# A change to a kernel

A Trainium2 kernel in Tile for eight cores. Each change is traced through the code before it is run; then its result is given, and at the end why.

## The inputs

From the reference program:

~~~python
kernel_name = 'mk_adaln_d1_jaxref_r8_b2aa2c'
~~~

The reference program's inputs, by name, type and shape, before any split over the cores:

~~~text
L0_attn_x: bfloat16 [32, 256, 128]
L0_attn_W_qkv: bfloat16 [3072, 128]
L0_attn_b_qkv: bfloat16 [3072]
L0_attn_W_o: bfloat16 [128, 1024]
L0_attn_b_o: bfloat16 [128]
L0_ffn_gate_weight: bfloat16 [32, 128]
L0_ffn_gate_bias: bfloat16 [32]
L0_ffn_w_gate: bfloat16 [32, 128, 64]
L0_ffn_w_up: bfloat16 [32, 128, 64]
L0_ffn_w_down: bfloat16 [32, 64, 128]
L0_ffn_shared_w_gate: bfloat16 [128, 64]
L0_ffn_shared_w_up: bfloat16 [128, 64]
L0_ffn_shared_w_down: bfloat16 [64, 128]
L0_ffn_anchor_w_gate: bfloat16 [16, 128, 32]
L0_ffn_anchor_w_up: bfloat16 [16, 128, 32]
L0_ffn_anchor_w_down: bfloat16 [16, 32, 128]
L0_c: bfloat16 [32, 128]
L0_wmod: bfloat16 [128, 768]
~~~

## The kernel

This version passes the check below. Lines that stand in the diff are not repeated here, as marked.

~~~python
from contextlib import ExitStack
from concourse import mybir
from concourse.kernels.custom_comms.mesh import tile_mesh_allgather_device
F32 = mybir.dt.float32
BF16 = mybir.dt.bfloat16
ACT = mybir.ActivationFunctionType
ALU = mybir.AluOpType
AX = mybir.AxisListType
NEG = -1.0e30
def input_shard_spec():
    ax = ("core_a", "core_b", "hbm")
    return {"L0_attn_x": (ax, None, None), "L0_c": (ax, None)}
def kernel(tc, ins, outs):
    nc = tc.nc
    x, out = ins["L0_attn_x"], outs[0]
    rg = [list(range(8))]
    V, A, G = nc.vector, nc.scalar, nc.gpsimd
    def mm(o, lhsT, rhs, start, stop):
        nc.tensor.matmul(o, lhsT=lhsT, rhs=rhs, start=start, stop=stop, skip_group_check=True)
    es = ExitStack()
    with es:
        cp = es.enter_context(tc.sbuf_pool(name="const", bufs=1))
        wk = es.enter_context(tc.sbuf_pool(name="work", bufs=2))
        pt = es.enter_context(tc.sbuf_pool(name="pt", bufs=4))
# ... lines 25 to 46 stand in the diff
        nc.sync.dma_start(out=borow[:], in_=ins["L0_attn_b_o"].rearrange("(o e) -> o e", o=1))
        gwn = ct([32, 128], BF16, "gwn")
        nc.sync.dma_start(out=gwn[:], in_=ins["L0_ffn_gate_weight"][:, :])
        gb16 = ct([128, 32], BF16, "gb16")
        nc.sync.dma_start(
# ... lines 52 to 66 stand in the diff
        V.memset(eps2[:], 1.1920929e-07)
        mhalf = ct([128, 4], F32, "mhalf")
        V.memset(mhalf[:], -0.5)
        maskM = ct([128, 4, 128], BF16, "maskM")
        G.memset(maskM[:], 0.0)
        G.affine_select(
            out=maskM[:], in_=maskM[:], pattern=[[0, 4], [1, 128]], compare_op=ALU.is_ge,
            fill=NEG, base=0, channel_multiplier=-1,
        )
        WqT = ct([128, 8, 128], BF16, "WqT")
        WkT = ct([128, 8, 128], BF16, "WkT")
# ... lines 78 to 84 stand in the diff
        bob = ct([1, 4, 128], BF16, "bob")
        dgb = ct([128, 4, 128], BF16, "dgb")
        gwT = ct([128, 32], BF16, "gwT")
        nT = ct([128, 1024], BF16, "nT")
        qes = ExitStack()
        qkp = qes.enter_context(tc.sbuf_pool(name="qkp", bufs=1))
        qT = qkp.tile([128, 8, 1024], BF16, name="qT")
        kT = qkp.tile([128, 8, 1024], BF16, name="kT")
        X1 = ct([128, 8, 128], F32, "X1")
        h2T = ct([128, 1024], BF16, "h2T")
        cwT = ct([48, 1024], BF16, "cwT")
        outS = ct([128, 8, 128], BF16, "outS")
        cwd = nc.dram_tensor("cwd", [48, 1024], BF16)
        wg = ct([128, 42 * 64], BF16, "wg")
# ... lines 99 to 131 stand in the diff
            sgn = ct([128, 2, 4], F32, "sgn")
            V.tensor_scalar(sgn[:], gv, 0.0, 2.0, ALU.is_ge, ALU.mult)
            V.tensor_scalar(sgn[:], sgn[:], -1.0, None, ALU.add)
            V.tensor_tensor(gc[:], gv, sgn[:], ALU.mult)
            V.scalar_tensor_tensor(gc[:], gc[:], 0.25, sgn[:], ALU.max, ALU.mult)
            dga = ct([128, 4, 128], BF16, "dga")
            for b in range(4):
                G.tensor_scalar(dga[:, b], ident[:], gc[:, 0, b:b + 1], 1.0, ALU.mult, ALU.mult)
            yield
            yield
            gp = mtile([128, 4, 128], F32)
            mm(gp[:], ones[:], dga[:], True, True)
            A.copy(gaB[:], gp[:])
            for b in range(4):
                G.tensor_scalar(dgb[:, b], ident[:], gc[:, 1, b:b + 1], 1.0, ALU.mult, ALU.mult)
            tp = mtile([128, 8, 128], BF16)
            for j in range(8):
                nc.tensor.transpose(tp[:, j], Won[:, j * 128:(j + 1) * 128], ident[:])
            woT = ct([128, 8, 128], BF16, "woT")
            A.copy(woT[:], tp[:])
            yield
            for b in range(4):
                G.tensor_tensor(WoTb[:, b], woT[:],
                                gaB[:, b].unsqueeze(1).to_broadcast([128, 8, 128]), ALU.mult)
                G.tensor_tensor(bob[:, b], borow[:], gaB[0:1, b], ALU.mult)
# ... lines 157 to 277 stand in the diff
            vc = (2 * g + par) * 256
            t0 = b * 256
            mm(vp[:], ones[0:1, :], bv[:, vc:vc + 256].unsqueeze(1).to_broadcast([1, 2, 256]), True, False)
            for k in range(2):
                mm(vp[:, k], nT[:, t0 + k * 128:t0 + k * 128 + 128], wvf[:, vc:vc + 256], False, True)
            st_[u]["vp"] = vp
        def vscale(u):
            d = st_[u]
            r = pt.tile([128, 8], F32, name="r")
            V.reciprocal(r[:], d["sm"][:])
            Vs = pt.tile([128, 8, 64], BF16, name="Vs")
            V.tensor_tensor(Vs[:], d["vp"][:].rearrange("p k (i d) -> p (k i) d", d=64),
                            r[:].unsqueeze(2).to_broadcast([128, 8, 64]), ALU.mult)
            d["Vs"] = Vs
        zts = {}
        def zstep(u, ih, eng):
            b, g, _ = units[u]
            if b not in zts:
                zts[b] = wk.tile([128, 8, 256], BF16, name="zT")
            zp = mtile([128, 2, 256], F32)
            for par, uu in ((0, u - 1), (1, u)):
                P = slice(par * 64, par * 64 + 64)
                d = st_[uu]
                for j in range(2):
                    i = 2 * ih + j
                    mm(zp[P, j], d["Vs"][:, i], d["P0"][:, i], j == 0, False)
                    mm(zp[P, j, 128:256], d["Vs"][:, 4 + i], d["P1"][:, i], False, True)
            j0 = 4 * g + 2 * ih
            if eng is A:
                A.copy(zts[b][:, j0:j0 + 2], zp[:])
            else:
                V.tensor_copy(zts[b][:, j0:j0 + 2], zp[:])
        def outproj(b):
            zT = zts[b]
            yp = mtile([128, 2, 128], F32)
            for k in range(2):
# ... lines 314 to 320 stand in the diff
            st = wk.tile([128, 2, 6], F32, name="st2")
            mv = wk.tile([128, 2, 2], F32, name="mv2")
            for k in range(2):
                V.bn_stats(st[:, k], src[:, k])
                V.bn_aggr(mv[:, k], st[:, k])
            rs = wk.tile([128, 2], F32, name="rs2")
            G.tensor_scalar(rs[:], mv[:, :, 1], 1e-5, 1.0, ALU.add, ALU.mult)
            G.tensor_tensor(rs[:], rs[:], mhalf[:, 0:2], ALU.pow)
            xh = wk.tile([128, 2, 128], BF16, name="xh2")
            for k in range(2):
                G.tensor_scalar(xh[:, k], src[:, k], mv[:, k, 0:1], rs[:, k:k + 1],
                                ALU.subtract, ALU.mult)
            yield
# ... lines 334 to 340 stand in the diff
            lp = mtile([128, 4, 32], F32)
            for k in range(4):
                mm(lp[:, k], h2T[:, t0 + k * 128:t0 + (k + 1) * 128], gwT[:], k == 0, True)
            s = wk.tile([128, 4, 32], F32, name="s")
            if hb == 0:
                A.activation(s[:], lp[:], ACT.Exp, scale=-1.0)
                V.tensor_scalar(s[:], s[:], 1.0, None, ALU.add)
                V.reciprocal(s[:], s[:])
            else:
                A.activation(s[:], lp[:], ACT.Tanh, scale=0.5)
                V.tensor_scalar(s[:], s[:], 0.5, 0.5, ALU.mult, ALU.add)
            yield
            scb = wk.tile([128, 4, 4, 8], F32, name="scb")
            scf = scb[:].rearrange("p k a b -> p k (a b)")
            V.tensor_tensor(scf, s[:], gb16[:].unsqueeze(1).to_broadcast([128, 4, 32]), ALU.add)
            m8 = wk.tile([128, 4, 4, 8], F32, name="m8")
            for k in range(4):
                for a in range(4):
                    V.max(m8[:, k, a], scb[:, k, a])
            gs = wk.tile([128, 4, 8], F32, name="gs")
            G.memset(gs[:], NEG)
            V.tensor_tensor(gs[:, :, 0:4], m8[:, :, :, 0], m8[:, :, :, 1], ALU.add)
            gm = wk.tile([128, 4, 8], F32, name="gm")
            for k in range(4):
                V.max(gm[:, k], gs[:, k])
            yield
            pen = wk.tile([128, 4, 4], F32, name="pen")
            V.tensor_tensor(pen[:], gs[:, :, 0:4], gm[:, :, 1:2].to_broadcast([128, 4, 4]), ALU.is_ge)
            V.tensor_scalar(pen[:], pen[:], -1.0, 1.0e30, ALU.add, ALU.mult)
            msk = wk.tile([128, 4, 4, 8], F32, name="msk")
            mskf = msk[:].rearrange("p k a b -> p k (a b)")
            V.tensor_tensor(
                msk[:].rearrange("p k a b -> p (k a) b"), scb[:].rearrange("p k a b -> p (k a) b"),
                pen[:].rearrange("p k a -> p (k a)").unsqueeze(2).to_broadcast([128, 16, 8]), ALU.add)
            t8 = wk.tile([128, 4, 8], F32, name="t8")
            for k in range(4):
                V.max(t8[:, k], mskf[:, k])
            w = wk.tile([128, 4, 32], F32, name="w")
            V.tensor_tensor(w[:], mskf, t8[:, :, 5:6].to_broadcast([128, 4, 32]), ALU.is_ge)
            V.tensor_tensor(w[:], w[:], s[:], ALU.mult)
            ws = wk.tile([128, 4], F32, name="ws")
            V.tensor_reduce(ws[:], w[:], AX.X, ALU.add)
            yield
            V.tensor_scalar(ws[:], ws[:], 1e-20, 5.0, ALU.add, ALU.mult)
            V.reciprocal(ws[:], ws[:])
            cw = wk.tile([128, 4, 48], BF16, name="cw")
            V.tensor_tensor(cw[:, :, 0:32], w[:], ws[:].unsqueeze(2).to_broadcast([128, 4, 32]), ALU.mult)
            oh = wk.tile([128, 4, 16, 2], F32, name="oh")
            V.tensor_tensor(oh[:].rearrange("p k a b -> p k (a b)"), mskf,
                            t8[:, :, 0:1].to_broadcast([128, 4, 32]), ALU.is_ge)
            oh2 = wk.tile([128, 4, 16], F32, name="oh2")
            V.tensor_tensor(oh2[:], oh[:, :, :, 0], oh[:, :, :, 1], ALU.max)
            V.tensor_scalar(cw[:, :, 32:48], oh2[:], 0.1, None, ALU.mult)
            yield
            tp = mtile([48, 4, 128], BF16)
            for k in range(4):
                nc.tensor.transpose(tp[:, k], cw[:, k], ident[:])
            hs = slice(t0, t0 + 512)
# ... lines 399 to 407 stand in the diff
                                  in_=av[e].unsqueeze(0).to_broadcast([32, 4, 512]))
        def moe_weights():
            V.tensor_copy(wg[0:1, 0:1], nT[0:1, 0:1])
            V.tensor_copy(wu[0:1, 0:1], nT[0:1, 0:1])
            V.tensor_copy(wd[0:1, 0:16, 0:1], nT[0:1, 0:16].unsqueeze(2))
            for t, n in ((wg, "gate"), (wu, "up")):
                nc.sync.dma_start(out=t[:, 0:2048].rearrange("h (e i) -> h e i", i=64),
                                  in_=ins["L0_ffn_w_" + n].rearrange("e h i -> h e i"))
                nc.sync.dma_start(out=t[:, 2048:2560].rearrange("h (e i) -> h e i", i=32),
                                  in_=ins["L0_ffn_anchor_w_" + n].rearrange("e h i -> h e i"))
                nc.sync.dma_start(out=t[:, 2560:2624], in_=ins["L0_ffn_shared_w_" + n][:, :])
            nc.sync.dma_start(out=wd[:, 0:16],
                              in_=ins["L0_ffn_w_down"].rearrange("(m e) i h -> (e i) m h", e=2))
# ... lines 421 to 437 stand in the diff
            def add(self, g):
                self.chains.append(g)
            def step(self):
                for g in list(self.chains):
                    try:
                        next(g)
                    except StopIteration:
                        self.chains.remove(g)
            def flush(self):
# ... lines 447 to 493 stand in the diff
            zstep(15, 1, V)
            yield
            yield from outproj(3)
# ... lines 497 to 504 stand in the diff
                c, m = items[i]
                hs = slice(c * 512, c * 512 + 512)
                n = 64 if m == 20 else 128
                g_ = gp.tile([128, 512], F32, name="g_")
                u_ = gp.tile([128, 512], F32, name="u_")
                mm(g_[0:n], wg[:, m * 128:m * 128 + n], h2T[:, hs], True, True)
                mm(u_[0:n], wu[:, m * 128:m * 128 + n], h2T[:, hs], True, True)
                s_ = pt.tile([128, 512], BF16, name="s_")
                A.activation(s_[0:n], g_[0:n], ACT.Silu)
                return g_, u_, s_, n
            def mid(i, fr):
                c, m = items[i]
# ... lines 517 to 528 stand in the diff
                    eng.tensor_tensor(a2[:], a_[:], cwB[:, m, hs], ALU.mult)
                    a_ = a2
                return a_, n
            def back(i, am):
                c, m = items[i]
                a_, n = am
                if m == 20:
                    acc[c] = gp.tile([128, 512], F32, name="op")
                mm(acc[c][:], wd[0:n, m], a_[0:n], m == 20, m == 19)
                if m == 19:
                    fo = wk.tile([128, 512], BF16, name="fo")
# ... lines 540 to 547 stand in the diff
                if i == 20:
                    fill.flush()
                if i < N:
                    fr[i] = front(i)
                if 0 <= i - 1 < N:
                    am[i - 1] = mid(i - 1, fr.pop(i - 1))
                if i < 20:
# ... lines 555 to 564 stand in the diff
~~~

## The check

Each version is built for the chip and then run in the instruction-level simulator with its race detector on. The run must end, and the outputs must be finite and agree with the reference within bounds. A version can fail by a data race, a semaphore race, a deadlock, NaN or inf, wrong values, a read of memory that it has not written, or a refusal by the build. The simulator fills memory that was never written with NaN and refuses most reads of bytes that still belong to an earlier tile. Tile gives a tile its slot at its first write; tiles of one tag take their slots in the order in which the code first writes them, while other ready work may be reordered; a deadlock over slots is found when the kernel is built.

## Change 1, to the kernel above

~~~diff
--- before.py
+++ after.py
@@ -25,22 +25,25 @@
         def ct(shape, dt, name):
             return cp.tile(shape, dt, name=name)
         X = ct([128, 8, 128], BF16, "X")
-        xv = x.rearrange("b (k p) d -> p (b k) d", p=128)
-        nc.sync.dma_start(out=X[:, 0:4], in_=xv[:, 0:4])
+        xv = x.rearrange("b (p k) d -> p b (k d)", k=2)
+        Xv = X[:].rearrange("p (b k) d -> p b (k d)", k=2)
         c4 = ct([4, 128], BF16, "c4")
         nc.scalar.dma_start(out=c4[:], in_=ins["L0_c"][:, :])
+        A.preload_act_table_set("natural_log_exp_and_others")
+        nc.sync.dma_start(out=Xv[:, 0], in_=xv[:, 0])
         wmod = ct([128, 768], BF16, "wmod")
-        nc.scalar.dma_start(out=wmod[:], in_=ins["L0_wmod"][:, :])
+        nc.sync.dma_start(out=wmod[:], in_=ins["L0_wmod"][:, :])
         Wn = ct([128, 8, 384], BF16, "Wn")
         wsrc = ins["L0_attn_W_qkv"].rearrange("(j p c) D -> p j (c D)", p=128, c=3)
-        nc.sync.dma_start(out=Wn[:, 0:4], in_=wsrc[:, 0:4])
+        nc.scalar.dma_start(out=Wn[:, 0:4], in_=wsrc[:, 0:4])
+        nc.sync.dma_start(out=Xv[:, 1], in_=xv[:, 1])
         b8 = ct([8, 384], BF16, "b8")
-        nc.scalar.dma_start(out=b8[:], in_=ins["L0_attn_b_qkv"].rearrange("(j e) -> j e", j=8))
-        nc.scalar.dma_start(out=Wn[:, 4:8], in_=wsrc[:, 4:8])
+        nc.sync.dma_start(out=b8[:], in_=ins["L0_attn_b_qkv"].rearrange("(j e) -> j e", j=8))
+        nc.sync.dma_start(out=Wn[:, 4:8], in_=wsrc[:, 4:8])
         cwB = ct([128, 20, 1024], BF16, "cwB")
         brow = cwB[0:1, 0:3].rearrange("o a b -> o (a b)")
         nc.sync.dma_start(out=brow, in_=ins["L0_attn_b_qkv"].rearrange("(o e) -> o e", o=1))
-        nc.sync.dma_start(out=X[:, 4:8], in_=xv[:, 4:8])
+        nc.sync.dma_start(out=Xv[:, 2:4], in_=xv[:, 2:4])
         Won = ct([128, 1024], BF16, "Won")
         nc.sync.dma_start(out=Won[:], in_=ins["L0_attn_W_o"][:, :])
         borow = ct([1, 128], BF16, "borow")
@@ -52,15 +55,14 @@
             out=gb16[:],
             in_=ins["L0_ffn_gate_bias"].rearrange("(o e) -> o e", o=1).to_broadcast([128, 32]),
         )
-        A.preload_act_table_set("natural_log_exp_and_others")
+        ones = ct([128, 128], BF16, "ones")
+        V.memset(ones[:], 1.0)
         ident = ct([128, 128], BF16, "ident")
         G.memset(ident[:], 1.0)
         G.affine_select(
             out=ident[:], in_=ident[:], pattern=[[1, 128]], compare_op=ALU.is_equal,
             fill=0.0, base=0, channel_multiplier=-1,
         )
-        ones = ct([128, 128], BF16, "ones")
-        V.memset(ones[:], 1.0)
         eps1 = ct([128, 1], F32, "eps1")
         V.memset(eps1[:], 1e-5)
         eps2 = ct([128, 1], F32, "eps2")
@@ -78,7 +80,7 @@
         WvT = ct([128, 8, 128], BF16, "WvT")
         wvf = WvT[:].rearrange("p a b -> p (a b)")
         WoTb = ct([128, 4, 8, 128], BF16, "WoTb")
-        bcol = ct([128, 3, 8], F32, "bcol")
+        bcol = ct([128, 8], BF16, "bcol")
         bv = ct([1, 1024], BF16, "bv")
         mod = ct([128, 6, 4], F32, "mod")
         gaB = ct([128, 4, 128], BF16, "gaB")
@@ -99,33 +101,37 @@
         wu = ct([128, 42 * 64], BF16, "wu")
         wd = ct([128, 21, 128], BF16, "wd")
         mps = es.enter_context(tc.psum_pool(name="mps", bufs=2))
+        mcur = [mps]
+        es2 = ExitStack()
         def mtile(shape, dt, name="m"):
-            return mps.tile(shape, dt, name=name, tag="m")
+            return mcur[0].tile(shape, dt, name=name, tag="m")
         def rsqrt_act(o, i, scale, eps):
             A.activation(o, i, ACT.Ln, bias=eps, scale=scale)
             A.activation(o, o, ACT.Exp, scale=-0.5)
         scT = ct([128, 2, 4], BF16, "scT")
-        def modulation():
-            sg = wk.tile([4, 128], F32, name="sg")
-            A.activation(sg[:], c4[:], ACT.Exp, scale=-1.0)
+        def warm(n):
+            ps = mtile([128, 4, 128], F32, name="warm")
+            for _ in range(n):
+                mm(ps[:], ones[:], ones[:].unsqueeze(1).to_broadcast([128, 4, 128]), True, True)
+        def mod_a():
+            cps = mtile([128, 4], BF16)
+            nc.tensor.transpose(cps[:], c4[:], ident[0:4, 0:4])
+            sg = wk.tile([128, 4], F32, name="sg")
+            A.activation(sg[:], cps[:], ACT.Exp, scale=-1.0)
             V.tensor_scalar(sg[:], sg[:], 1.0, None, ALU.add)
             V.reciprocal(sg[:], sg[:])
-            scf = wk.tile([4, 128], F32, name="scf")
-            V.tensor_tensor(scf[:], sg[:], c4[:], ALU.mult)
-            sc4 = wk.tile([4, 2, 128], BF16, name="sc4")
-            V.tensor_copy(sc4[:, 0], scf[:])
-            V.tensor_tensor(sc4[:, 1], scf[:], sc4[:, 0], ALU.subtract)
-            scps = mtile([128, 2, 4], BF16)
-            for v in range(2):
-                nc.tensor.transpose(scps[:, v], sc4[:, v], ident[0:4, 0:4])
-            V.tensor_copy(scT[:], scps[:])
+            scf = wk.tile([128, 4], F32, name="scf")
+            V.tensor_tensor(scf[:], sg[:], cps[:], ALU.mult)
+            V.tensor_copy(scT[:, 0], scf[:])
+            V.tensor_tensor(scT[:, 1], scf[:], scT[:, 0], ALU.subtract)
+        def mod_b():
             mp = mtile([128, 6, 4], F32)
             for j in range(6):
                 for v in range(2):
                     mm(mp[:, j], wmod[:, j * 128:(j + 1) * 128], scT[:, v], j == 0 and v == 0, v == 1)
             V.tensor_copy(mod[:], mp[:])
-            V.tensor_scalar(mod[:, 1], mod[:, 1], 1.0, None, ALU.add)
-            V.tensor_scalar(mod[:, 4], mod[:, 4], 1.0, None, ALU.add)
+            cv = mod[:].rearrange("p (a c) b -> p a c b", a=2)[:, :, 1]
+            V.tensor_scalar(cv, cv, 1.0, None, ALU.add)
         def gates():
             gv = mod[:].rearrange("p (a c) b -> p a c b", a=2)[:, :, 2]
             gc = ct([128, 2, 4], F32, "gc")
@@ -157,121 +163,113 @@
             tp = mtile([128, 32], BF16)
             nc.tensor.transpose(tp[:], gwn[:], ident[0:32, 0:32])
             V.tensor_copy(gwT[:], tp[:])
-        def ln1(hb):
-            late = hb == 1
-            src = X[:, 4 * hb:4 * hb + 4]
-            st = wk.tile([128, 4, 6], F32, name="st")
-            mv = wk.tile([128, 4, 2], F32, name="mv")
-            for k in range(4):
-                V.bn_stats(st[:, k], src[:, k])
+        def ln1(b):
+            late = b >= 2
+            st = wk.tile([128, 2, 6], F32, name="st")
+            mv = wk.tile([128, 2, 2], F32, name="mv")
+            for k in range(2):
+                V.bn_stats(st[:, k], X[:, 2 * b + k])
+            for k in range(2):
                 V.bn_aggr(mv[:, k], st[:, k])
-            rs = wk.tile([128, 4], F32, name="rs")
+            rs = wk.tile([128, 2], F32, name="rs")
             rsqrt_act(rs[:], mv[:, :, 1], 1.0, eps1[:])
-            xh = wk.tile([128, 4, 128], BF16, name="xh")
-            for k in range(4):
-                eng = G if late or k == 3 else V
-                eng.tensor_scalar(xh[:, k], src[:, k], mv[:, k, 0:1], rs[:, k:k + 1],
-                                  ALU.subtract, ALU.mult)
+            xh = wk.tile([128, 2, 128], BF16, name="xh")
+            for k in range(2):
+                (G if late else V).tensor_scalar(xh[:, k], X[:, 2 * b + k], mv[:, k, 0:1], rs[:, k:k + 1],
+                                                 ALU.subtract, ALU.mult)
             yield
             if late:
                 yield
+            tp = mtile([128, 2, 128], BF16)
+            for k in range(2):
+                nc.tensor.transpose(tp[:, k], xh[:, k], ident[:])
+            hT = wk.tile([128, 256], BF16, name="hT")
+            hq = wk.tile([128, 256], BF16, name="hq")
+            tpf = tp[:].rearrange("p k t -> p (k t)")
+            sa, ca = mod[:, 0, b:b + 1], mod[:, 1, b:b + 1]
+            A.activation(hq[:], tpf, ACT.Square, bias=sa, scale=ca)
+            V.tensor_scalar(hT[:], tpf, ca, sa, ALU.mult, ALU.add)
+            yield
+            sq = mtile([128, 256], F32)
+            mm(sq[:], ones[:], hq[:], True, True)
+            rr = wk.tile([128, 256], F32, name="rr")
+            rsqrt_act(rr[:], sq[:], 1.0 / 128, eps2[:])
+            (G if late else V).tensor_tensor(
+                nT[:, b * 256:b * 256 + 256].rearrange("f (p k) -> f k p", k=2),
+                hT[:].rearrange("f (k p) -> f k p", k=2), rr[:].rearrange("f (k p) -> f k p", k=2), ALU.mult)
+        def w_prep(c, W, g, eng):
             tp = mtile([128, 4, 128], BF16)
-            for k in range(4):
-                nc.tensor.transpose(tp[:, k], xh[:, k], ident[:])
-            hT = wk.tile([128, 512], BF16, name="hT")
-            hq = wk.tile([128, 512], BF16, name="hq")
-            tpf = tp[:].rearrange("p k t -> p (k t)")
-            for i in range(2):
-                b = 2 * hb + i
-                c = slice(i * 256, i * 256 + 256)
-                sa, ca = mod[:, 0, b:b + 1], mod[:, 1, b:b + 1]
-                V.tensor_scalar(hT[:, c], tpf[:, c], ca, sa, ALU.mult, ALU.add)
-                A.activation(hq[:, c], tpf[:, c], ACT.Square, bias=sa, scale=ca)
-            yield
-            sq = mtile([128, 512], F32)
-            mm(sq[:], ones[:], hq[:], True, True)
-            rr = wk.tile([128, 512], F32, name="rr")
-            rsqrt_act(rr[:], sq[:], 1.0 / 128, eps2[:])
-            (G if late else V).tensor_tensor(nT[:, hb * 512:hb * 512 + 512], hT[:], rr[:], ALU.mult)
-        def wqk_prep(c, W, eng):
-            tp = mtile([128, 8, 128], BF16)
-            for j in range(8):
-                nc.tensor.transpose(tp[:, j], Wn[:, j, c * 128:(c + 1) * 128], ident[:])
+            for j in range(4):
+                nc.tensor.transpose(tp[:, j], Wn[:, 4 * g + j, c * 128:(c + 1) * 128], ident[:])
+            dst = W[:, 4 * g:4 * g + 4]
             if eng is A:
-                A.copy(W[:], tp[:])
-            else:
-                eng.tensor_copy(W[:], tp[:])
+                A.copy(dst, tp[:])
+            else:
+                eng.tensor_copy(dst, tp[:])
         def bias_prep():
-            tp = mtile([128, 3, 8], BF16)
-            b8v = b8[:].rearrange("j (p c) -> j c p", c=3)
-            for c in range(3):
-                nc.tensor.transpose(tp[:, c], b8v[:, c], ident[0:8, 0:8])
+            tp = mtile([128, 8], BF16)
+            nc.tensor.transpose(tp[:], b8[:].rearrange("j (p c) -> j c p", c=3)[:, 1], ident[0:8, 0:8])
             V.tensor_copy(bcol[:], tp[:])
-        def wv_prep():
-            tp = mtile([128, 8, 128], BF16)
-            for j in range(8):
-                nc.tensor.transpose(tp[:, j], Wn[:, j, 256:384], ident[:])
+        def wv_prep(g):
+            tp = mtile([128, 4, 128], BF16)
+            for j in range(4):
+                nc.tensor.transpose(tp[:, j], Wn[:, 4 * g + j, 256:384], ident[:])
             wv = wvf.rearrange("p (g par j d) -> p g par j d", g=2, par=2, j=4)
-            tv = tp[:].rearrange("p a b -> p (a b)").rearrange(
-                "p (g j par d) -> p g par j d", g=2, par=2, j=4)
-            for g in range(2):
-                V.tensor_copy(wv[:, g], tv[:, g])
+            tv = tp[:].rearrange("p j (par d) -> p par j d", par=2)
+            V.tensor_copy(wv[:, g], tv)
             bsrc = brow.rearrange("o (g j par d c) -> o g c par j d", g=2, j=4, par=2, c=3)
             bdst = bv[:].rearrange("o (g par j d) -> o g par j d", g=2, par=2, j=4)
-            for g in range(2):
-                G.tensor_copy(bdst[:, g], bsrc[:, g, 2])
-        def qk(hb, j, c, eng):
-            tsl = slice(hb * 512, hb * 512 + 512)
+            G.tensor_copy(bdst[:, g], bsrc[:, g, 2])
+        def qk(b, jj, c):
+            tsl = slice(b * 256, b * 256 + 256)
             W, dst = ((WqT, qT), (WkT, kT))[c]
-            ps = mtile([128, 512], F32)
-            mm(ps[:], W[:, j], nT[:, tsl], True, True)
-            if eng is A:
-                A.activation(dst[:, j, tsl], ps[:], ACT.Identity, bias=bcol[:, c, j:j + 1])
-            else:
-                V.tensor_scalar(dst[:, j, tsl], ps[:], bcol[:, c, j:j + 1], None, ALU.add)
+            ps = mtile([128, 2, 256], F32)
+            for i in range(2):
+                mm(ps[:, i], W[:, 2 * jj + i], nT[:, tsl], True, True)
+            d = dst[:, 2 * jj:2 * jj + 2, tsl]
+            if c == 0:
+                A.copy(d, ps[:])
+            else:
+                V.tensor_tensor(d, ps[:], bcol[:, 2 * jj:2 * jj + 2].unsqueeze(2).to_broadcast([128, 2, 256]),
+                                ALU.add)
         units = [(b, g, par) for b in range(4) for g in range(2) for par in range(2)]
         st_ = {}
-        def scores(u, sps):
+        def scores(u, half):
             b, g, par = units[u]
             P = slice(par * 64, par * 64 + 64)
             t0 = b * 256
-            sp = sps.tile([128, 3, 4, 128], F32, name="sp")
-            for bank in (0, 2):
-                mm(sp[:, bank], ident[:], maskM[:], True, False)
-            for i in range(4):
-                pr = 4 * g + i
-                k0 = kT[P, pr, t0:t0 + 128]
-                q0 = qT[P, pr, t0:t0 + 128]
-                q1 = qT[P, pr, t0 + 128:t0 + 256]
-                mm(sp[:, 0, i], k0, q0, False, True)
-                mm(sp[:, 1, i], k0, q1, i == 0, True)
-            for i in range(4):
-                pr = 4 * g + i
-                mm(sp[:, 2, i], kT[P, pr, t0 + 128:t0 + 256], qT[P, pr, t0 + 128:t0 + 256], False, True)
-            st_[u] = dict(sp=sp)
-        def maxes(u):
+            d = st_.setdefault(u, {})
+            if half == 0:
+                sp = d["sA"] = sps.tile([128, 2, 4, 128], F32, name="sA")
+                nm = d["nA"] = pt.tile([128, 4], F32, name="nA")
+                mm(sp[:, 0], ident[:], maskM[:], True, False)
+                for i in range(4):
+                    k0 = kT[P, 4 * g + i, t0:t0 + 128]
+                    mm(sp[:, 0, i], k0, qT[P, 4 * g + i, t0:t0 + 128], False, True)
+                    mm(sp[:, 1, i], k0, qT[P, 4 * g + i, t0 + 128:t0 + 256], i == 0, True)
+                V.tensor_reduce(nm[:], sp[:].rearrange("p a i q -> p i a q"), AX.XY, ALU.max, negate=True)
+            else:
+                sp = d["sB"] = sps.tile([128, 4, 128], F32, name="sB")
+                nm = d["nB"] = pt.tile([128, 4], F32, name="nB")
+                mm(sp[:], ident[:], maskM[:], True, False)
+                for i in range(4):
+                    mm(sp[:, i], kT[P, 4 * g + i, t0 + 128:t0 + 256], qT[P, 4 * g + i, t0 + 128:t0 + 256],
+                       False, True)
+                V.tensor_reduce(nm[:], sp[:], AX.X, ALU.max, negate=True)
+        def exps(u, half):
             d = st_[u]
-            sp = d["sp"]
-            nm = pt.tile([128, 8], F32, name="nm")
-            V.tensor_reduce(nm[:, 0:4], sp[:, 0:2].rearrange("p a i q -> p i a q"), AX.XY, ALU.max,
-                            negate=True)
-            V.tensor_reduce(nm[:, 4:8], sp[:, 2], AX.X, ALU.max, negate=True)
-            d["nm"] = nm
-        def exps(u):
-            d = st_[u]
-            sp, nm = d["sp"], d["nm"]
-            sm = pt.tile([128, 8], F32, name="sm")
-            P0 = pt.tile([128, 4, 256], BF16, name="P0")
-            P1 = pt.tile([128, 4, 128], BF16, name="P1")
-            for i in range(4):
-                A.activation(P0[:, i].rearrange("p (a q) -> p a q", a=2), sp[:, 0:2, i], ACT.Exp,
-                             bias=nm[:, i:i + 1], accum_out=sm[:, i:i + 1])
-            yield
-            for i in range(4):
-                A.activation(P1[:, i], sp[:, 2, i], ACT.Exp, bias=nm[:, 4 + i:5 + i],
-                             accum_out=sm[:, 4 + i:5 + i])
-            d.update(sm=sm, P0=P0, P1=P1)
-            yield
+            if half == 0:
+                sm = d["sm"] = pt.tile([128, 8], F32, name="sm")
+                P0 = d["P0"] = pt.tile([128, 4, 256], BF16, name="P0")
+                for i in range(4):
+                    A.activation(P0[:, i].rearrange("p (a q) -> p a q", a=2), d["sA"][:, 0:2, i], ACT.Exp,
+                                 bias=d["nA"][:, i:i + 1], accum_out=sm[:, i:i + 1])
+            else:
+                sm = d["sm"]
+                P1 = d["P1"] = pt.tile([128, 4, 128], BF16, name="P1")
+                for i in range(4):
+                    A.activation(P1[:, i], d["sB"][:, i], ACT.Exp, bias=d["nB"][:, i:i + 1],
+                                 accum_out=sm[:, 4 + i:5 + i])
         def values(u):
             b, g, par = units[u]
             vp = mtile([128, 2, 256], F32)
@@ -314,7 +312,7 @@
                 mm(yp[:, k], ident[:], X[:, 2 * b + k], k == 0, False)
                 mm(yp[:, k], ones[0:1, :], bob[:, b], False, False)
                 for j in range(8):
-                    mm(yp[:, k], zT[:, j, k * 128:(k + 1) * 128], WoTb[:, b, j], False, j == 7)
+                    mm(yp[:, k], zT[:, j].rearrange("f (p k) -> f k p", k=2)[:, k], WoTb[:, b, j], False, j == 7)
             A.copy(X1[:, 2 * b:2 * b + 2], yp[:])
             yield
             src = X1[:, 2 * b:2 * b + 2]
@@ -334,7 +332,7 @@
             tp = mtile([128, 2, 128], BF16)
             for k in range(2):
                 nc.tensor.transpose(tp[:, k], xh[:, k], ident[:])
-            V.tensor_scalar(h2T[:, b * 256:b * 256 + 256], tp[:].rearrange("p k t -> p (k t)"),
+            V.tensor_scalar(h2T[:, b * 256:b * 256 + 256].rearrange("f (p k) -> f k p", k=2), tp[:],
                             mod[:, 4, b:b + 1], mod[:, 3, b:b + 1], ALU.mult, ALU.add)
         def router(hb):
             t0 = hb * 512
@@ -399,9 +397,10 @@
             V.tensor_copy(cwT[:, hs], tp[:].rearrange("p k t -> p (k t)"))
             nc.sync.dma_start(out=cwd[:, hs], in_=cwT[:, hs])
             ev = cwd[0:32, hs].rearrange("(m e) t -> e m t", e=2)
-            for e in range(2):
-                nc.sync.dma_start(out=cwB[e * 64:(e + 1) * 64, 0:16, hs],
-                                  in_=ev[e].unsqueeze(0).to_broadcast([64, 16, 512]))
+            for m0 in range(0, 16, 4):
+                for e in range(2):
+                    nc.sync.dma_start(out=cwB[e * 64:(e + 1) * 64, m0:m0 + 4, hs],
+                                      in_=ev[e, m0:m0 + 4].unsqueeze(0).to_broadcast([64, 4, 512]))
             av = cwd[32:48, hs].rearrange("(m e) t -> e m t", e=4)
             for e in range(4):
                 nc.sync.dma_start(out=cwB[e * 32:(e + 1) * 32, 16:20, hs],
@@ -421,17 +420,6 @@
             nc.sync.dma_start(out=wd[:, 16:20],
                               in_=ins["L0_ffn_anchor_w_down"].rearrange("(m e) i h -> (e i) m h", e=4))
             nc.sync.dma_start(out=wd[0:64, 20], in_=ins["L0_ffn_shared_w_down"][:, :])
-        modulation()
-        for _ in ln1(0):
-            pass
-        wqk_prep(0, WqT, A)
-        wqk_prep(1, WkT, V)
-        bias_prep()
-        for j in range(4):
-            qk(0, j, 0, A)
-            qk(0, j, 1, V)
-        wv_prep()
-        moe_weights()
         class Fill:
             def __init__(self):
                 self.chains = []
@@ -447,47 +435,76 @@
                 while self.chains:
                     self.step()
         fill = Fill()
-        qk1 = [(1, j, c) for j in range(8) for c in range(2)]
-        starts = {0: [lambda: ln1(1)], 1: [gates]}
-        nqk = {5: 6, 6: 6, 7: 4}
         ET = mybir.EngineType
-        with tc.psum_pool(name="sps", bufs=2) as sps, tc.manual_schedule(
-                engines={ET.PE, ET.Activation, ET.DVE}):
-            scores(0, sps)
-            maxes(0)
-            for u in range(16):
-                if u:
-                    vscale(u - 1)
-                if u + 1 < 16:
-                    if u == 7:
-                        for _ in range(4):
-                            if qk1:
-                                qk(*qk1.pop(0), V)
-                    scores(u + 1, sps)
-                    maxes(u + 1)
-                e = exps(u)
-                next(e)
-                if u and u % 2 == 0:
-                    zstep(u - 1, 0, V if u < 8 else A)
-                    zstep(u - 1, 1, V)
-                if u == 0:
-                    for j in range(4, 8):
-                        qk(0, j, 0, A)
-                        qk(0, j, 1, V)
-                for k in range(min(nqk.get(u, 0), len(qk1))):
-                    qk(*qk1.pop(0), A if k % 3 else V)
-                next(e)
-                for g in starts.get(u, []):
-                    fill.add(g())
-                fill.step()
-                if u and u % 4 == 0:
-                    fill.add(outproj(u // 4 - 1))
-                if u == 11:
-                    fill.add(router(0))
-                values(u)
-            fill.flush()
-            vscale(15)
+        man = es.enter_context(tc.manual_schedule(engines={ET.PE, ET.Activation, ET.DVE}))
+        with tc.psum_pool(name="pro", bufs=6) as pro:
+            mcur[0] = pro
+            warm(5)
+            mod_a()
+            warm(2)
+            l0, l1 = ln1(0), ln1(1)
+            next(l0)
+            mod_b()
+            warm(2)
+            next(l0)
+            w_prep(0, WqT, 0, A)
+            next(l0, None)
+            w_prep(1, WkT, 0, V)
+            bias_prep()
+            qk(0, 0, 0)
+            qk(0, 0, 1)
+            qk(0, 1, 0)
+            qk(0, 1, 1)
+            next(l1)
+            wv_prep(0)
+            mcur[0] = mps
+        moe_weights()
+        sps = es2.enter_context(tc.psum_pool(name="sps", bufs=2, reuse_waits="tile"))
+        scores(0, 0)
+        scores(0, 1)
+        scores(1, 0)
+        scores(1, 1)
+        qkw = [(b, 2 * g + i, c) for b in range(4) for g in range(2) for i in range(2) for c in range(2)][4:]
+        def nqk(n):
+            for _ in range(n):
+                if qkw:
+                    qk(*qkw.pop(0))
+        starts = {1: gates, 2: lambda: ln1(2), 5: lambda: ln1(3)}
+        for u in range(16):
+            if u:
+                vscale(u - 1)
+            exps(u, 0)
+            if u >= 2:
+                zstep(u - 1 - u % 2, u % 2, A if u >= 14 else V)
+            if u == 0:
+                w_prep(0, WqT, 1, A)
+                w_prep(1, WkT, 1, V)
+                nqk(4)
+                next(l1)
+            else:
+                nqk(1)
+            if u + 2 < 16:
+                scores(u + 2, 0)
+            exps(u, 1)
+            if u:
+                nqk(1)
+            if u == 0:
+                next(l1, None)
+                wv_prep(1)
+            if u in starts:
+                fill.add(starts[u]())
+            fill.step()
+            if u in (6, 10, 14):
+                fill.add(outproj((u - 6) // 4))
+            if u == 12:
+                fill.add(router(0))
+            if u + 2 < 16:
+                scores(u + 2, 1)
+            values(u)
+        vscale(15)
+        fill.flush()
         qes.close()
+        es2.close()
         lp = es.enter_context(tc.sbuf_pool(name="late", bufs=1, reuse_waits="tile"))
         def fin():
             zstep(15, 0, A)
@@ -497,8 +514,15 @@
             yield
             yield from router(1)
         fill.add(fin())
-        with tc.psum_pool(name="gup", bufs=2, reuse_waits="tile") as gp, tc.manual_schedule(
-                engines={ET.PE, ET.Activation, ET.DVE}):
+        every = [lp.tile([128, 8, 512], BF16, name=f"every{c}") for c in range(2)]
+        def send(c):
+            mine = outS[:, 4 * c:4 * c + 4].rearrange("p a b -> p (a b)")
+            tile_mesh_allgather_device(tc, every[c][:], mine, "R p f -> S p R f", replica_groups=rg)
+            for r in range(8):
+                nc.sync.dma_start(
+                    out=out[4 * r + 2 * c:4 * r + 2 * c + 2].rearrange("b (p k) d -> p b (k d)", k=2),
+                    in_=every[c][:, r].rearrange("p (b a) -> p b a", b=2))
+        with tc.psum_pool(name="gup", bufs=2, reuse_waits="tile") as gp:
             items = [(c, m) for c in range(2) for m in [20] + list(range(20))]
             acc = {}
             def front(i):
@@ -517,12 +541,7 @@
                 hs = slice(c * 512, c * 512 + 512)
                 g_, u_, s_, n = fr
                 a_ = pt.tile([128, 512], BF16, name="a_")
-                if m % 3 == 1:
-                    us = pt.tile([128, 512], BF16, name="us")
-                    A.copy(us[0:n], u_[0:n])
-                    V.tensor_tensor(a_[0:n], us[0:n], s_[0:n], ALU.mult)
-                else:
-                    V.tensor_tensor(a_[0:n], u_[0:n], s_[0:n], ALU.mult)
+                V.tensor_tensor(a_[0:n], u_[0:n], s_[0:n], ALU.mult)
                 if m < 20:
                     a2 = pt.tile([128, 512], BF16, name="a2")
                     eng = G if m % 5 in (0, 2, 4) else V
@@ -540,8 +559,10 @@
                     A.copy(fo[:], acc[c][:])
                     fp = gp.tile([128, 4, 128], F32, name="op")
                     for t in range(4):
-                        mm(fp[:, t], fo[:, t * 128:(t + 1) * 128], dgb[:, 2 * c + t // 2], t == 0, True)
+                        fv = fo[:, t // 2 * 256:t // 2 * 256 + 256].rearrange("f (p k) -> f k p", k=2)
+                        mm(fp[:, t], fv[:, t % 2], dgb[:, 2 * c + t // 2], t == 0, True)
                     V.tensor_tensor(outS[:, 4 * c:4 * c + 4], fp[:], X1[:, 4 * c:4 * c + 4], ALU.add)
+                    send(c)
             fr, am = {}, {}
             N = len(items)
             for i in range(N + 4):
@@ -555,10 +576,3 @@
                     fill.step()
                 if 0 <= i - 4 < N:
                     back(i - 4, am.pop(i - 4))
-        every = lp.tile([128, 8, 1024], BF16, name="every")
-        mine = outS[:].rearrange("p a b -> p (a b)")
-        tile_mesh_allgather_device(tc, every[:], mine, "R p f -> S p R f", replica_groups=rg)
-        for r in range(8):
-            nc.sync.dma_start(
-                out=out[4 * r:4 * r + 4].rearrange("b (k p) d -> p (b k) d", p=128),
-                in_=every[:, r].rearrange("p (a d) -> p a d", d=128))
~~~

### Trace

1. The diff, in order.
 - Loads: `X` takes token 2p+k through `xv`/`Xv`. DMA queues are reassigned, and `ones` and the table preload move earlier.
 - `bcol` becomes [128,8] BF16, for one of the three bias columns.
 - `mtile` draws from `mcur[0]`. `warm`, `mod_a` and `mod_b` replace `modulation`.
 - `ln1` goes per batch (256 columns), and `w_prep`/`wv_prep` per half of the pairs.
 - `qk(b, jj, c)` does two pairs, and the bias is added for c=1 only.
 - `scores`/`exps` are halved, with PSUM tags `sA` and `sB`.
 - `outproj` and `h2T` take the new token order. The `cwB` loads are split.
 - The driver is new: pool `pro` (6 bufs), `sps`, list `qkw`, `nqk`, `starts`.
 - The MoE part sends twice, into `every0` and `every1`. The `us` copy is removed.

2. PSUM space. `mps` has 2 slots of one 2 KiB bank. In the prologue `pro` adds 6, total 8. Later `sA` is [128,2,4,128] F32, 4 KiB or 2 banks, and `sB` 1 bank, times 2 bufs: 6+2 = 8. After `es2.close()`, `g_`, `u_` and `op` take 2 each: 6+2 = 8. The Trainium skill's PSUM page gives 8 banks per partition, so all three phases fit.

3. Prologue slots. Tiles of tag m in `pro` are first written in the order warm, cps, warm, mp, warm, tp, then w_prep's tp as the seventh, which takes the first warm's slot. Each tile's readers stand directly after its writers in the text, so on PE, Activation and DVE no slot waits on a later reader. `next(l1)` before `wv_prep(0)` stops at the first yield and takes no PSUM.

4. Token order. Does `nT` keep natural order? `tp[:, k]` holds tokens 2p+k in column p, and the output view `"f (p k) -> f k p"` writes column 2p+k. `outproj` reads `zT[:, j]` through the same view to meet `X[:, 2 * b + k]`, `h2T` is written through it, and `fv[:, t % 2]` undoes it before adding `X1`. The order is consistent.

5. Dropped bias. Does removing q's bias change the values? `mm(sp[:, 0, i], k0, ...)` puts keys on partitions, and `V.tensor_reduce` and `accum_out` run over the free axis, which is q. The terms bq·k and bq·bk are constant along that axis and cancel in the normalization by `r`. The term q·bk varies and is kept: `bias_prep` transposes column 1 of `(p c)`, the column the old code used for `kT`. This closes.

6. New operands in `mod_a`. `cps` is a BF16 transpose of `c4` [4,128] by `ident[0:4, 0:4]`, giving [128,4], an even unit-step run. ScalarE and VectorE read it from PSUM, which the PSUM page allows for any dtype; `V.tensor_tensor(scf[:], sg[:], cps[:], ...)` has one PSUM input. `qk`'s VectorE add also has one, `ps`; `bcol` is in SBUF. Legal.

7. `sps` rotation. At u, `scores(u+2, 0)` follows `exps(u, 0)`, the last reader of `sA(u)`; `scores(u+2, 1)` follows `exps(u, 1)` for `sB`. Two slots suffice. `P0` of units 0 and 1 is last read by `zstep(1, 1)` at u=3, and the fifth `P0` comes at u=4, with 4 slots. No cycle.

8. Who writes `kT` before `scores` reads it? `qkw` runs over b, jj = 2g+i, c. The `[4:]` removes (0,0,0), (0,0,1), (0,1,0), (0,1,1), which the prologue did. Before the loop, `scores(0)` and `scores(1)` are units (0,0,0) and (0,0,1), needing pairs 0 to 3 of batch 0: `qk` jj=0 and 1 write them. Closed.

9. First trips.
 - u=0: `nqk(4)` pops (0,2,0), (0,2,1), (0,3,0), (0,3,1), after both `w_prep` calls for g=1. `scores(2, 0)` needs pairs 4 to 7 of batch 0: all written.
 - u=1: the first `nqk(1)` pops (1,0,0), then `scores(3, 0)` (batch 0, fine); the second pops (1,0,1).
 - u=2: the first `nqk(1)` pops (1,1,0), the q side of pairs 2 and 3. Next comes `scores(u + 2, 0)` = `scores(4, 0)`, unit (1,0,0), t0=256.

10. `scores(4, 0)` loops i = 0..3 and takes `k0 = kT[P, 4 * g + i, t0:t0 + 128]`, that is pairs 0, 1, 2, 3. Pairs 2 and 3 of `kT` for batch 1 are written only by (1,1,1), through `d = dst[:, 2 * jj:2 * jj + 2, tsl]`. Has that been popped? Three pops of batch 1 stand before the read. The fourth is the `if u: nqk(1)` after `exps(u, 1)`, later in the same trip. Does anything else write those bytes? `kT` is a single tile of `qkp`, written only by `qk`. So `kT[0:64, 2:4, 256:384]` is read before any write. Tile takes dependencies from the written order, and PE is manually scheduled, so the later write waits for the read instead of preceding it. No race results; the read simply finds never-written bytes.

11. Middle trip. u=3 pops (1,2,0) and (1,2,1). At u=4 the first pop is (1,3,0), then `scores(6, 0)` reads pairs 4 to 7, where (1,3,1) is missing. The lag recurs every second trip: two pops per trip give the four per group, but the fourth comes after the first half of the scores. The list runs out at u=14, so the last groups have the same lag.

12. `nT` for batch 2. `ln1(2)` is added and stepped at u=2. With `late` it needs four steps: u=2 (xh), u=3 (extra yield), u=4 (tp, hT), u=5 (`sq`, `nT`). Batch 1's eight pops take u=1 to 4, so u=5 pops (2,0,0) and (2,0,1), both before `fill.step()` of u=5. They read `nT[:, 512:768]` unwritten: a second fault of the same kind, later. `ln1(3)`, added at u=5, ends at u=8, and batch 3's pops begin at u=9, so that one closes.

13. `every0` and `every1` are 8 KiB each per partition, together the former 16 KiB. The body of the allgather helper is not printed, so nothing is concluded about its second call. It lies after the faults above in any case.

14. Ranking. The read in step 10 is met first, on every schedule, at u=2; step 12 follows at u=5. No build limit was found to intervene. The bytes are NaN-filled, but the cause and first event is the read of `kT` that nothing has written. Forecast: the version fails by reading unwritten memory, with NaN on the way as the nearest alternative label.

Verdict before the run: it reads memory that it has not written, or goes out of bounds (chance of passing: 4 in 100).

### Result

The version read memory that it had not written, or went out of bounds.

~~~text
concourse.bass_interp.WorkerFailure: Worker process crashed during simulation: 1 (exit code 1), 2 (exit code 1), 3 (exit code 1), 4 (exit code 1), 5 (exit code 1), 6 (exit code 1), 7 (exit code 1), 8 (exit code 1)
Worker 1 raised RuntimeError: Attempt to read data for sbuf tensor kT_159 (id: 35) accessed memory that's uninitialized
(The other workers' errors are in this exception's `raised`, and on stderr.)
~~~

## Trying a fix

Step 10 names the message's read of `kT_159` (id 35): `scores(4, 0)` precedes the pop of (1,1,1). Steps 11 and 12 give its repeats and the late `nT` of batch 2. A repair needs four pops before each group's first `scores`, and `ln1(2)` finished by u=4.

~~~diff
--- before.py
+++ after.py
@@ -470,5 +470,5 @@
                 if qkw:
                     qk(*qkw.pop(0))
-        starts = {1: gates, 2: lambda: ln1(2), 5: lambda: ln1(3)}
+        starts = {1: lambda: ln1(2), 2: gates, 5: lambda: ln1(3)}
         for u in range(16):
             if u:
@@ -483,10 +483,8 @@
                 next(l1)
             else:
-                nqk(1)
+                nqk(2)
             if u + 2 < 16:
                 scores(u + 2, 0)
             exps(u, 1)
-            if u:
-                nqk(1)
             if u == 0:
                 next(l1, None)
~~~

Groups of four now complete at u=2, 4, 6, 8, 10 and 12, each before the `scores(u + 2, 0)` that needs them. `ln1(2)` ends at u=4, ahead of batch 2's pops at u=5; `gates` ends at u=5, ahead of `outproj(0)` at u=7. No tile is added, and each `ps` is read directly after its writes. The main risk is hidden behind the first fault: two allgather calls through a helper whose body is not printed. Chance of passing: 69 in 100.

The patched version passed the check.

The pass confirms the new order of pops and chains in the simulator (not run on a chip), and covers both allgather calls. The patch cures the fault: the `qk` calls and `ln1(2)` precede their readers. It gives up the placement of one `qk` after `exps(u, 1)`, and starts `gates` a trip later. The swap in `starts` was not tested alone, so the run does not prove that hunk separately.

## Why change 1 failed

Tile takes a dependency from program order, so a read that stands before its only write has nothing to wait for, and the write is ordered after it. Before the change, twelve calls of `qk1` were made at u=5 and u=6 and the last four at u=7 before `scores(u + 1, sps)`, while `ln1(1)` had finished at u=3. A chip would be harmed too, by the same code order: scores built from stale `kT` bytes (not run).

The trace in hindsight. The forecast was right. Step 10 decided it: three pops of batch 1 stand before the read, and the fourth comes after.

Step 11 is false in "The list runs out at u=14". `qkw` holds 28 entries, `nqk(4)` leaves 24, and two per trip from u=1 empty it at u=12. The lag it describes still holds at every even trip from u=2 to u=12.

Step 12's second fault, `nT` of batch 2 read at u=5 before its write, holds by the code, but no run showed it. The patched version does not have it: `ln1(2)` ends at u=4 and batch 2 is first popped at u=5. Step 13 left the unprinted allgather helper open; the patched version passed with both of its calls.

To carry over. When work is spread over loop trips from a list, count the pops that precede each consumer inside the trip, trip by trip, and check that the producers of their inputs stand before them in program order, in the same trip or an earlier one.
